# A change to a kernel

A Trainium2 kernel in Tile for eight cores. Each change is traced through the code before it is run; then its result is given, and at the end why.

## The inputs

From the reference program:

~~~python
kernel_name = 'mk_decoder_postln_d1_seqx_r8_bb0b5a'
~~~

The reference program's inputs, by name, type and shape, before any split over the cores:

~~~text
x: bfloat16 [16, 128, 128]
ctx_1024: bfloat16 [16, 128, 128]
L0_attn_Wq: bfloat16 [128, 128]
L0_attn_bq: bfloat16 [128]
L0_attn_Wk: bfloat16 [128, 128]
L0_attn_bk: bfloat16 [128]
L0_attn_Wv: bfloat16 [128, 128]
L0_attn_bv: bfloat16 [128]
L0_attn_Wo: bfloat16 [128, 128]
L0_attn_bo: bfloat16 [128]
L0_attn_Weq: bfloat16 [128, 128]
L0_attn_beq: bfloat16 [128]
L0_attn_Wek: bfloat16 [128, 128]
L0_attn_bek: bfloat16 [128]
L0_attn_amp_w: bfloat16 [16, 128]
L0_attn_amp_b: bfloat16 [16]
L0_attn_ph_w: bfloat16 [16, 128]
L0_attn_ph_b: bfloat16 [16]
L0_attn_mix_w: bfloat16 [16, 8, 8]
L0_attn_mix_b: bfloat16 [16, 8]
L0_attn_ln_g: bfloat16 [128]
L0_attn_ln_b: bfloat16 [128]
L0_xattn_Wq: bfloat16 [128, 128]
L0_xattn_bq: bfloat16 [128]
L0_xattn_Wk: bfloat16 [128, 128]
L0_xattn_bk: bfloat16 [128]
L0_xattn_Wv: bfloat16 [128, 128]
L0_xattn_bv: bfloat16 [128]
L0_xattn_Wo: bfloat16 [128, 128]
L0_xattn_bo: bfloat16 [128]
L0_ffn_gate_w: bfloat16 [16, 128]
L0_ffn_w1: bfloat16 [16, 128, 64]
L0_ffn_w3: bfloat16 [16, 128, 64]
L0_ffn_w2: bfloat16 [16, 64, 128]
~~~

## The kernel

This version passes the check below.

~~~python
from contextlib import ExitStack
import ml_dtypes
import numpy as np
from concourse import mybir
from concourse.libnrt import PhysicalAddress, get_dma_mask_from_physical, logical_to_physical_core_id
BF = mybir.dt.bfloat16
FH = mybir.dt.float16
F32 = mybir.dt.float32
I32 = mybir.dt.int32
ALU = mybir.AluOpType
AF = mybir.ActivationFunctionType
ET = mybir.EngineType
P = 128
H = 16
HD = 8
ISC = float(1.0 / np.sqrt(8.0))
RHI = 1e25
RT = float(np.sqrt(128.0))
R130 = float(np.sqrt(128.0 / 130.0))
def input_shard_spec():
    s = (("core_a", "core_b", "hbm"), None, None)
    return {"x": s, "ctx_1024": s}
def _tables():
    p = np.arange(P)
    mask4 = ((p[:, None] % 32) // 8 == np.arange(4)[None, :]).astype(np.float32)
    blk = ((p[:, None] // 8) == np.arange(H)[None, :]).astype(np.float32)
    sel = np.zeros((P, 8, P), np.float32)
    for a in range(8):
        for q in range(P):
            sel[2 * a + q // 64, a, q] = 1.0
    pos = 2 * (p % 64) + p // 64
    dec = 0.5 * np.exp(-0.1 * np.abs(pos[:, None] - pos[None, :]).astype(np.float32))
    bf = ml_dtypes.bfloat16
    return np.concatenate([mask4, blk], axis=1).astype(bf), sel.reshape(P, 1024).astype(bf), dec.astype(np.float32)
def _eps_cols():
    e = np.sqrt(64e-5)
    a = np.float16(e)
    return float(a), float(np.float16(e - float(a)))
def kernel(tc, ins, outs):
    nc = tc.nc
    out = outs[0]
    V, S, G, T = nc.vector, nc.scalar, nc.gpsimd, nc.tensor
    tb_np, sel_np, dec_np = _tables()
    tb_d = nc.inline_tensor(tb_np, name="c_tb")
    sel_d = nc.inline_tensor(sel_np, name="c_sel")
    dec_d = nc.inline_tensor(dec_np, name="c_dec")
    with (
        tc.sbuf_pool(name="const", bufs=1) as cp,
        tc.sbuf_pool(name="work", bufs=1) as wp,
        tc.sbuf_pool(name="exps", bufs=8) as ep,
        tc.psum_pool(name="sc", bufs=4) as scp,
        tc.psum_pool(name="mm", bufs=4) as mp,
        tc.manual_schedule(),
        ExitStack() as stack,
    ):
        def row(ap):
            return ap.rearrange("(o p) -> o p", o=1)
        def col(ap):
            return ap.rearrange("(p o) -> p o", o=1)
        A = lambda k: ins["L0_attn_" + k]
        X = lambda k: ins["L0_xattn_" + k]
        def load(eng, name, shape, src, dt=BF):
            t = cp.tile(shape, dt, name=name)
            eng.dma_start(out=t[:], in_=src)
            return t
        S.preload_act_table_set("silu_and_others")
        br = cp.tile([P, 160], BF, name="br")
        V.memset(br[:], 0.0)
        ones = cp.tile([P, 256], BF, name="ones")
        V.memset(ones[:], 1.0)
        apb = br[:, 0:32]
        xvrow = br[:, 32:160]
        sp, gp = nc.sync, nc.gpsimd
        x_sb = load(sp, "x_sb", [P, 2, P], ins["x"][:, :, :].rearrange("b t d -> t b d"))
        ident = cp.tile([P, P], BF, name="ident")
        G.memset(ident[:], 1.0)
        G.affine_select(out=ident[:], in_=ident[:], pattern=[[-1, P]], compare_op=ALU.is_equal, fill=0.0, base=0, channel_multiplier=1)
        Weq = load(gp, "Weq", [P, P], A("Weq")[:, :])
        tb = load(gp, "tb", [P, 20], tb_d[:, :])
        Wek = load(sp, "Wek", [P, P], A("Wek")[:, :])
        beq = load(gp, "beq", [P, 1], col(A("beq")[:]))
        bek = load(gp, "bek", [P, 1], col(A("bek")[:]))
        Wk = load(sp, "Wk", [P, P], A("Wk")[:, :])
        Wq = load(sp, "Wq", [P, P], A("Wq")[:, :])
        apw = cp.tile([32, P], BF, name="apw")
        sp.dma_start(out=apw[0:16, :], in_=A("amp_w")[:, :])
        sp.dma_start(out=apw[16:32, :], in_=A("ph_w")[:, :])
        gp.dma_start(out=apb[0:1, 0:16], in_=row(A("amp_b")[:]))
        gp.dma_start(out=apb[0:1, 16:32], in_=row(A("ph_b")[:]))
        bqc = load(gp, "bqc", [P, 1], col(A("bq")[:]))
        mixn = load(sp, "mixn", [P, HD], A("mix_w").rearrange("h o d -> (h o) d"))
        dec = load(sp, "dec", [P, P], dec_d[:, :], F32)
        Wv = load(sp, "Wv", [P, P], A("Wv")[:, :])
        rv = cp.tile([P, 256], BF, name="rv")
        bd = cp.tile([P, H, HD], BF, name="bd")
        G.tensor_tensor(bd[:], mixn[:].unsqueeze(1).to_broadcast([P, H, HD]), tb[:, 4:20].unsqueeze(2).to_broadcast([P, H, HD]), ALU.mult)
        G.tensor_copy(rv[:, 0:P], ident[:])
        bvc = load(gp, "bvc", [P, 1], col(A("bv")[:]))
        mbc = load(gp, "mbc", [P, 1], A("mix_b")[:, :].rearrange("h (d o) -> (h d) o", o=1))
        Wo = load(sp, "Wo", [P, P], A("Wo")[:, :])
        c_sb = load(sp, "c_sb", [P, 2, P], ins["ctx_1024"][:, :, :].rearrange("b t d -> t b d"))
        xWk = load(sp, "xWk", [P, P], X("Wk")[:, :])
        xWv = load(sp, "xWv", [P, P], X("Wv")[:, :])
        lnb = load(sp, "lnb", [P, P], row(A("ln_b")[:]).to_broadcast([P, P]))
        lng = load(sp, "lng", [P, P], row(A("ln_g")[:]).to_broadcast([P, P]))
        xWq = load(sp, "xWq", [P, P], X("Wq")[:, :])
        xWo = load(sp, "xWo", [P, P], X("Wo")[:, :])
        gw = load(sp, "gw", [16, P], ins["L0_ffn_gate_w"][:, :])
        boc = load(sp, "boc", [P, 1], col(A("bo")[:]))
        xbqc = load(sp, "xbqc", [P, 1], col(X("bq")[:]))
        sp.dma_start(out=xvrow[0:1, :], in_=row(X("bv")[:]))
        xboc = load(sp, "xboc", [P, 1], col(X("bo")[:]))
        w2 = load(sp, "w2", [P, 8, P], ins["L0_ffn_w2"][:, :, :].rearrange("(a e) i o -> (e i) a o", e=2))
        sel = load(sp, "sel", [P, 8, P], sel_d[:, :].rearrange("e (a q) -> e a q", a=8))
        w1 = load(sp, "w1", [P, 16, 64], ins["L0_ffn_w1"][:, :, :].rearrange("e h i -> h e i"))
        w3 = load(sp, "w3", [P, 16, 64], ins["L0_ffn_w3"][:, :, :].rearrange("e h i -> h e i"))
        pid = cp.tile([P, P], BF, name="pid")
        V.tensor_copy(pid[:].rearrange("p (s t) -> p s t", s=2), ident[:].rearrange("p (t s) -> p s t", s=2))
        nhz = cp.tile([P, 2], F32, name="nhz")
        V.memset(nhz[:, 0:1], -0.5)
        V.memset(nhz[:, 1:2], 0.0)
        nhalf = nhz[:, 0:1]
        vaug = wp.tile([P, 2, H, 9], FH, name="vaug")
        V.memset(vaug[:, :, :, 8:9], 1.0)
        v2aug = wp.tile([P, 2, H, 9], FH, name="v2aug")
        V.memset(v2aug[:, :, :, 8:9], 1.0)
        ea, eb = _eps_cols()
        epsc = cp.tile([P, 2], FH, name="epsc")
        V.memset(epsc[:], 0.0)
        for r, e in ((0, ea), (32, eb)):
            V.memset(epsc[r : r + 1, 0:1], e)
            V.memset(epsc[r : r + 1, 1:2], -e)
        em = [wp.tile([P, P], BF, name=f"em{b}") for b in range(2)]
        for b in range(2):
            V.memset(em[b][:], 0.0)
        every = wp.tile([64, 2, 8, 256], BF, name="every")
        FILL = {"s0": 2, "s1": 8, "x10": 15, "x11": 1, "c0": 2, "c1": 2, "x20": 2, "x21": 1, "ctx1": 6, "gpt1": 6, "q20": 4, "q21": 3}
        def warm(ap, n):
            for _ in range(n):
                T.matmul(ap, lhsT=ones[:, 0:P], rhs=ones[:, 0:P], start=True, stop=True, skip_group_check=True)
        def warmt(ap, n):
            idn = identh if ap.dtype == FH else ident
            for _ in range(n):
                T.transpose(ap, idn[:], idn[:])
        def tps(srcs, name="ps_t", dt=BF, idn=None):
            ps = mp.tile([P, len(srcs), P], dt, name=name, tag="mm")
            for i, s in enumerate(srcs):
                T.transpose(ps[:, i, : s.shape[0]], s, ident[: s.shape[0], : s.shape[0]])
            return ps
        def flat(t):
            return t.rearrange("p a b -> p (a b)")
        identh = cp.tile([P, P], FH, name="identh")
        V.tensor_copy(identh[:], ident[:])
        cen = cp.tile([P, P], BF, name="cen")
        V.tensor_scalar(cen[:], ident[:], -1.0 / P, None, ALU.add)
        cenh = cp.tile([P, P], FH, name="cenh")
        V.tensor_scalar(cenh[:], ident[:], -1.0 / P, None, ALU.add)
        xT = cp.tile([P, 2, P], BF, name="xT")
        xTf = flat(xT[:])
        psx = mp.tile([P, 2, P], F32, name="psx", tag="mm")
        warm(psx[:, 0, :], 16)
        for b in range(2):
            T.matmul(psx[:, b, :], lhsT=x_sb[:, b, :], rhs=pid[:], start=True, stop=True)
        V.tensor_copy(xT[:], psx[:])
        wA = cp.tile([P, 2, P], BF, name="wA")
        peq = scp.tile([P, 256], F32, name="peq", tag="sc")
        pek = scp.tile([P, 256], F32, name="pek", tag="sc")
        ps = mp.tile([P, 2, P], BF, name="ps_t", tag="mm")
        T.transpose(ps[:, 0, :], Wek[:], ident[:])
        warm(peq[:, 0:P], 3)
        T.transpose(ps[:, 1, :], Weq[:], ident[:])
        S.copy(wA[:], ps[:])
        maskrep = cp.tile([P, 4, P], FH, name="maskrep")
        V.tensor_copy(maskrep[:], tb[:, 0:4].unsqueeze(2).to_broadcast([P, 4, P]))
        warm(peq[:, 0:P], 5)
        for i, t in ((1, peq), (0, pek)):
            T.matmul(t[:], lhsT=wA[:, i, :], rhs=xTf, start=True, stop=True, skip_group_check=True)
        ekT = wp.tile([P, 256], FH, name="ekT")
        eqT = wp.tile([P, 256], FH, name="eqT")
        qT = wp.tile([P, 256], FH, name="qT")
        kT = wp.tile([P, 256], FH, name="kT")
        eqm = [wp.tile([P, 4, P], FH, name=f"eqm{b}") for b in range(2)]
        qm = [wp.tile([P, 4, P], FH, name=f"qm{b}") for b in range(2)]
        q2m = [wp.tile([P, 4, P], FH, name=f"q2m{b}") for b in range(2)]
        def masked(eng, dst, src):
            eng.tensor_tensor(dst[:], src.unsqueeze(1).to_broadcast([P, 4, P]), maskrep[:], ALU.mult)
        S.activation(eqT[:], peq[:], AF.Identity, bias=beq[:])
        wA2 = cp.tile([P, 2, P], BF, name="wA2")
        ps = tps([Wk[:], Wq[:]])
        S.activation(ekT[:], pek[:], AF.Identity, bias=bek[:])
        S.copy(wA2[:], ps[:])
        masked(V, eqm[0], eqT[:, 0:P])
        ps = tps([apw[:]])
        apT = cp.tile([P, 32], BF, name="apT")
        S.copy(apT[:], ps[:, 0, 0:32])
        pk_ = mp.tile([P, 256], F32, name="pk_", tag="mm")
        pq_ = mp.tile([P, 256], F32, name="pq_", tag="mm")
        mmp = [mp, "mm"]
        sct = {}
        ctxt = {}
        def hslice(j):
            return slice(32 * j, 32 * j + 32)
        def E(b, j):
            sc = scp.tile([P, 4, P], F32, name="sc", tag="sc")
            sct[b, j] = sc
            T.matmul(sc[:], lhsT=ekT[hslice(j), b * P : b * P + P], rhs=eqm[b][hslice(j)], start=True, stop=False, skip_group_check=True)
        def M(b, j):
            sc = sct[b, j]
            V.tensor_tensor(sc[:], sc[:], dec[:].unsqueeze(1).to_broadcast([P, 4, P]), ALU.mult)
        exs = {}
        def SM(b, j):
            sc = sct[b, j]
            T.matmul(sc[:], lhsT=kT[hslice(j), b * P : b * P + P], rhs=qm[b][hslice(j)], start=False, stop=True, skip_group_check=True)
        def EX(b, j):
            ex = ep.tile([P, 4, P], BF, name="ex")
            exs[b, j] = ex
            S.activation(ex[:], sct[b, j][:], AF.Exp, scale=ISC)
        def AVn(b):
            ctxt[b] = mmp[0].tile([P, H, 9], F32, name="ctx", tag=mmp[1])
        def AV(b, j, va):
            for h in range(4):
                T.matmul(ctxt[b][:, 4 * j + h, :], lhsT=exs[b, j][:, h, :], rhs=va[:, b, 4 * j + h, :], start=True, stop=True)
        def CS(b, js=range(4)):
            for j in js:
                sc = scp.tile([P, 4, P], F32, name="sc", tag="sc")
                T.matmul(sc[:], lhsT=k2T[hslice(j), b * P : b * P + P], rhs=q2m[b][hslice(j)], start=True, stop=True, skip_group_check=True)
                sct[b, j] = sc
        def CX(b, j):
            ex = ep.tile([P, 4, P], BF, name="ex")
            exs[b, j] = ex
            S.activation(ex[:], sct[b, j][:], AF.Exp, scale=ISC)
        rall = wp.tile([P, 4, H], F32, name="rall")
        t12 = wp.tile([P, 2, 2, H, HD], F32, name="t12")
        D = {}
        def n1(b, slot, name):
            ctx = ctxt[b]
            r = rall[:, slot, :]
            V.reciprocal(r, ctx[:, :, 8:9].rearrange("p h o -> p (h o)"))
            cn = wp.tile([P, H, HD], FH, name="cn_" + name)
            V.tensor_tensor(cn[:], ctx[:, :, 0:8], r.unsqueeze(2).to_broadcast([P, H, HD]), ALU.mult)
            D["cn", name] = cn
        def nT(name):
            pt = mmp[0].tile([P, P], FH, name="pt", tag=mmp[1])
            if mmp[1] == "mm":
                warmt(pt[:], FILL.get(name, 0))
            T.transpose(pt[:], D["cn", name][:].rearrange("p h d -> p (h d)"), identh[:])
            D["pt", name] = pt
        def n2(name, eng=None):
            ct = wp.tile([P, P], FH, name="ct_" + name)
            (S.copy if eng is S else V.tensor_copy)(ct[:], D["pt", name][:])
            D["ct", name] = ct
        def opre(name, res_l, res_r, bc, pool=None, tag=None):
            po = (pool or mmp[0]).tile([P, 130], F32, name="po", tag=tag or mmp[1])
            T.matmul(po[:, 128:130], lhsT=ones[:, 0:P], rhs=epsc[:], start=True, stop=True, skip_group_check=True)
            T.matmul(po[:, 0:P], lhsT=res_l, rhs=res_r, start=True, stop=False, skip_group_check=True)
            T.matmul(po[:, 0:P], lhsT=bc[:].to_broadcast([P, P]), rhs=cen[:], start=False, stop=False, skip_group_check=True)
            D["po", name] = po
        def opr(name, wo):
            T.matmul(D["po", name][:, 0:P], lhsT=D["ct", name][:], rhs=wo, start=False, stop=True, skip_group_check=True)
        def rstd(name):
            po = D["po", name]
            junk = wp.tile([P, 130], BF, name="jk_" + name)
            ss = wp.tile([P, 1], F32, name="ss_" + name)
            S.activation(junk[:], po[:], AF.Square, accum_out=ss[:])
            rs = wp.tile([P, 1], F32, name="rs_" + name)
            G.tensor_tensor(rs[:], ss[:], nhalf, ALU.pow)
            D["rs", name] = rs
        def rstd2(name, ks=range(3)):
            if 0 in ks:
                st = D["st", name] = wp.tile([P, 6], F32, name="st_" + name)
                V.bn_stats(st[:], D["po", name][:])
            if 1 in ks:
                mv = D["mv", name] = wp.tile([P, 2], F32, name="mv_" + name)
                V.bn_aggr(mv[:], D["st", name][:])
            if 2 in ks:
                rs = D["rs", name] = wp.tile([P, 1], F32, name="rs_" + name)
                G.tensor_tensor(rs[:], D["mv", name][:, 1:2], nhalf, ALU.pow)
        x1T = wp.tile([P, 2, P], FH, name="x1T")
        x2T = wp.tile([P, 2, P], FH, name="x2T")
        res = wp.tile([P, 2, P], BF, name="res")
        def z1(b):
            z = wp.tile([P, P], F32, name=f"z{b}")
            V.tensor_tensor(z[:], D["po", f"s{b}"][:, 0:P], lngs[:], ALU.mult)
            D["z", b] = z
        def z2(b):
            z = D["z", b]
            V.scalar_tensor_tensor(z[:], z[:], D["rs", f"s{b}"][:], xb[:, b, :], ALU.mult, ALU.add)
        def z3(b):
            st = wp.tile([P, 6], F32, name=f"st{b}")
            V.bn_stats(st[:], D["z", b][:])
            D["st", b] = st
        def z4(b):
            mv = wp.tile([P, 2], F32, name=f"mv{b}")
            V.bn_aggr(mv[:], D["st", b][:])
            D["mv", b] = mv
        def z5(b):
            r2 = wp.tile([P, 1], F32, name=f"r2{b}")
            ve = wp.tile([P, 1], F32, name=f"ve{b}")
            V.tensor_scalar(ve[:], D["mv", b][:, 1:2], 1e-5, None, ALU.add)
            G.tensor_tensor(r2[:], ve[:], nhalf, ALU.pow)
            D["r2", b] = r2
        def x1n(b):
            x1 = wp.tile([P, P], FH, name=f"x1{b}")
            V.tensor_scalar(x1[:], D["z", b][:], D["mv", b][:, 0:1], D["r2", b][:], ALU.subtract, ALU.mult)
            pt = mmp[0].tile([P, P], FH, name="pt", tag=mmp[1])
            if mmp[1] == "mm":
                warmt(pt[:], FILL.get(f"x1{b}", 0))
            T.transpose(pt[:], x1[:], identh[:])
            D["pt", f"x1{b}"] = pt
        def x1t(b):
            V.tensor_copy(x1T[:, b, :], D["pt", f"x1{b}"][:])
            pq2 = mmp[0].tile([P, P], F32, name="pq2", tag=mmp[1])
            if mmp[1] == "mm":
                warm(pq2[:], FILL.get(f"q2{b}", 0))
            T.matmul(pq2[:], lhsT=xWqT[:], rhs=x1T[:, b, :], start=True, stop=True)
            D["pq2", b] = pq2
        def q2(b):
            V.scalar_tensor_tensor(q2m[b][:], D["pq2", b][:].unsqueeze(1).to_broadcast([P, 4, P]), xbqc[:], maskrep[:], ALU.add, ALU.mult)
        def x2n(b):
            x2 = wp.tile([P, P], FH, name=f"x2{b}")
            V.tensor_scalar(x2[:], D["po", f"c{b}"][:, 0:P], D["rs", f"c{b}"][:], R130, ALU.mult, ALU.mult)
            pt = mmp[0].tile([P, P], FH, name="pt", tag=mmp[1])
            if mmp[1] == "mm":
                warmt(pt[:], FILL.get(f"x2{b}", 0))
            T.transpose(pt[:], x2[:], identh[:])
            D["pt", f"x2{b}"] = pt
        def x2t(b):
            V.tensor_copy(x2T[:, b, :], D["pt", f"x2{b}"][:])
        def g1(b):
            pl = mmp[0].tile([P, 16], F32, name="pl", tag=mmp[1])
            T.matmul(pl[:], lhsT=x2T[:, b, :], rhs=gwT[:], start=True, stop=True)
            m8 = wp.tile([P, 8], F32, name=f"m8{b}")
            V.max(m8[:], pl[:])
            t = wp.tile([P, 16], F32, name=f"t{b}")
            S.activation(t[:], pl[:], AF.Tanh, scale=-1.0, bias=m8[:, 0:1])
            D["g", b] = (pl, m8, t)
        def g2(b, k):
            pl, m8, t = D["g", b]
            if k == 0:
                D["dn", b] = wp.tile([P, 16], F32, name=f"dn{b}")
                D["ev", b] = wp.tile([P, 16], F32, name=f"ev{b}")
                D["sm", b] = wp.tile([P, 1], F32, name=f"sm{b}")
            dn, ev, sm = D["dn", b], D["ev", b], D["sm", b]
            if k == 0:
                V.tensor_scalar(dn[:], t[:], 1.0, None, ALU.add)
            elif k == 1:
                V.reciprocal(dn[:], dn[:])
            elif k == 2:
                V.scalar_tensor_tensor(dn[:], t[:], 1.0, dn[:], ALU.subtract, ALU.mult)
            elif k == 3:
                V.scalar_tensor_tensor(ev[:], pl[:], m8[:, 3:4], dn[:], ALU.is_ge, ALU.mult, accum_out=sm[:])
            elif k == 4:
                V.reciprocal(sm[:], sm[:])
            else:
                V.tensor_scalar(em[b][:, 0:16], ev[:], sm[:], None, ALU.mult)
        def g3a(b):
            pt = mmp[0].tile([P, P], BF, name="pt", tag=mmp[1])
            if mmp[1] == "mm":
                warmt(pt[:], FILL.get(f"gpt{b}", 0))
            T.transpose(pt[:], em[b][:], ident[:])
            D["gpt", b] = pt
        def g3b(b):
            scT = wp.tile([P, P], BF, name=f"scT{b}")
            V.tensor_copy(scT[:], D["gpt", b][:])
            D["scT", b] = scT
        def gu(b, c, n):
            t = scp.tile([P, 4, P], F32, name=n, tag="sc")
            D[n, b, c] = t
            w = w1 if n == "g" else w3
            for k in range(4):
                a = 4 * c + k
                T.matmul(t[:, k, :], lhsT=w[:, 2 * a : 2 * a + 2, :].rearrange("p e i -> p (e i)"), rhs=x2T[:, b, :], start=True, stop=True)
        def silu(b, c):
            sg = wp.tile([P, 4, P], BF, name=f"sg{b}{c}")
            S.activation(sg[:], D["g", b, c][:], AF.Silu)
            D["sg", b, c] = sg
        def uev(b, c):
            ue = wp.tile([P, 4, P], BF, name=f"ue{b}{c}")
            S.copy(ue[:], D["u", b, c][:])
            D["ue", b, c] = ue
        def mulu(b, c, eng=V):
            sg = D["sg", b, c]
            u = D["ue", b, c] if ("ue", b, c) in D else D["u", b, c]
            eng.tensor_tensor(sg[:], sg[:], u[:], ALU.mult)
        def pbm(b, c):
            pb = mmp[0].tile([P, 4, P], F32, name="pb", tag=mmp[1])
            for k in range(4):
                T.matmul(pb[:, k, :], lhsT=sel[:, 4 * c + k, :], rhs=D["scT", b][:], start=True, stop=True)
            D["pb", b, c] = pb
        def actm(b, c):
            act = wp.tile([P, 4, P], BF, name=f"act{b}{c}")
            V.tensor_tensor(act[:], D["sg", b, c][:], D["pb", b, c][:], ALU.mult)
            D["act", b, c] = act
        def fpre(b, po=None):
            po = po or mmp[0].tile([P, 130], F32, name="po", tag=mmp[1])
            T.matmul(po[:, 128:130], lhsT=ones[:, 0:P], rhs=epsc[:], start=True, stop=True, skip_group_check=True)
            T.matmul(po[:, 0:P], lhsT=x2T[:, b, :], rhs=cenh[:], start=True, stop=False, skip_group_check=True)
            D["po", f"f{b}"] = po
        def w2m(b, c):
            po = D["po", f"f{b}"]
            for k in range(4):
                T.matmul(po[:, 0:P], lhsT=D["act", b, c][:, k, :], rhs=w2c[:, 4 * c + k, :], start=False, stop=c == 1 and k == 3, skip_group_check=True)
        def fin(b):
            V.tensor_scalar(res[:, b, :], D["po", f"f{b}"][:, 0:P], D["rs", f"f{b}"][:], RT, ALU.mult, ALU.mult)
        def send(b):
            recv = cc.sems[b]
            for arm in tc.SwitchCoreId([ET.Pool], n=128):
                rank = arm.logical % 8
                base = arm.logical - rank
                phys = [logical_to_physical_core_id(base + r, arm.node_id_4, trn_type="TRN2") for r in range(8)]
                masks = [get_dma_mask_from_physical(p, phys[0]) for p in phys]
                pa = PhysicalAddress.from_phys(phys[0])
                for i in range(2):
                    cc.remote_dma(every[:, b, rank, i * P : i * P + P], res[64 * i : 64 * i + 64, b, :], remote_sem=recv,
                                  pid=pa.pnc, routing_id=pa.rid, dma_engine_mask=masks[rank])
                if rank == 0:
                    cc.wait_inc(recv, 2 * sum(bin(m).count("1") for m in masks), acquire=[every[:]])
            ov = out[:, :, :].rearrange("(r b) (p s) d -> b p r (s d)", b=2, s=2)
            st = (nc.scalar if b else nc.sync).dma_start(out=ov[b], in_=every[:, b])
            if b == 1:
                tc.declare_no_dep(st.ins, D["store"], reason="the two stores write disjoint rows of out")
            D["store"] = st.ins
        def guard():
            ok = wp.tile([P, 64], BF, name="ok")
            lo = wp.tile([P, 64], BF, name="lo")
            rf = rall[:].rearrange("p s h -> p (s h)")
            G.tensor_scalar(lo[:], rf, 1e-30, None, ALU.is_ge)
            G.tensor_scalar(ok[:], rf, RHI, None, ALU.is_le)
            G.tensor_tensor(ok[:], ok[:], lo[:], ALU.mult)
            D["ok"] = ok
        def guard2():
            pc = mp.tile([1, 64], F32, name="pc", tag="mm")
            T.matmul(pc[:], lhsT=ones[:, 0:1], rhs=D["ok"][:], start=True, stop=True)
            jk = wp.tile([1, 64], F32, name="jk_ok")
            fl = wp.tile([1, 1], F32, name="fl")
            S.activation(jk[:], pc[:], AF.Copy, accum_out=fl[:])
            D["fl"] = fl
        def softq(b, j, sc, ctx, va):
            mx = wp.tile([P, 4], F32, name="mx")
            V.tensor_reduce(mx[:], sc[:], mybir.AxisListType.X, ALU.max)
            V.tensor_scalar(mx[:], mx[:], -ISC, None, ALU.mult)
            ex = ep.tile([P, 4, P], BF, name="ex")
            for m in range(4):
                S.activation(ex[:, m, :], sc[:, m, :], AF.Exp, scale=ISC, bias=mx[:, m : m + 1])
            tp = scp.tile([P, 4, P], BF, name="tp", tag="sc")
            for m in range(4):
                T.transpose(tp[:, m, :], ex[:, m, :], ident[:])
            ext = ep.tile([P, 4, P], BF, name="ex")
            V.tensor_copy(ext[:], tp[:])
            for m in range(4):
                T.matmul(ctx[:, 4 * j + m, :], lhsT=ext[:, m, :], rhs=va[:, b, 4 * j + m, :], start=True, stop=True)
        def slow():
            mmp[0], mmp[1] = scp, "sc"
            S.preload_act_table_set("exp_and_others")
            km1 = wp.tile([P, 4, P], FH, name="km1")
            km2 = wp.tile([P, 4, P], FH, name="km2")
            q2T = wp.tile([P, P], FH, name="q2T")
            for b in range(2):
                bs = slice(b * P, b * P + P)
                ctx = flat(D["pb", 1, b][:])[:, 0:144].rearrange("p (h d) -> p h d", d=9)
                ctxt[b] = ctx
                masked(V, km1, ekT[:, bs])
                masked(V, km2, kT[:, bs])
                for j in range(4):
                    sc = scp.tile([P, 4, P], F32, name="sc", tag="sc")
                    T.matmul(sc[:], lhsT=eqT[hslice(j), bs], rhs=km1[hslice(j)], start=True, stop=False, skip_group_check=True)
                    V.tensor_tensor(sc[:], sc[:], dec[:].unsqueeze(1).to_broadcast([P, 4, P]), ALU.mult)
                    T.matmul(sc[:], lhsT=qT[hslice(j), bs], rhs=km2[hslice(j)], start=False, stop=True, skip_group_check=True)
                    softq(b, j, sc, ctx, vaug)
                n1(b, b, f"s{b}")
                nT(f"s{b}")
                n2(f"s{b}")
                opre(f"s{b}", xT[:, b, :], cen[:], boc)
                opr(f"s{b}", wOc[:])
                rstd(f"s{b}")
                z1(b)
                z2(b)
                z3(b)
                z4(b)
                z5(b)
                x1n(b)
                x1t(b)
                S.activation(q2T[:], D["pq2", b][:], AF.Identity, bias=xbqc[:])
                masked(V, km1, k2T[:, bs])
                for j in range(4):
                    sc = scp.tile([P, 4, P], F32, name="sc", tag="sc")
                    T.matmul(sc[:], lhsT=q2T[hslice(j)], rhs=km1[hslice(j)], start=True, stop=True, skip_group_check=True)
                    softq(b, j, sc, ctx, v2aug)
                n1(b, 2 + b, f"c{b}")
                nT(f"c{b}")
                n2(f"c{b}")
                opre(f"c{b}", x1T[:, b, :], cenh[:], xboc)
                opr(f"c{b}", xWoc[:])
                rstd2(f"c{b}")
                x2n(b)
                x2t(b)
            S.preload_act_table_set("silu_and_others")
            for b in range(2):
                g1(b)
                for k in range(6):
                    g2(b, k)
                g3a(b)
                g3b(b)
                fpre(b, D["po", f"f{b}"])
                for c in range(2):
                    gu(b, c, "g")
                    gu(b, c, "u")
                    silu(b, c)
                    uev(b, c)
                    mulu(b, c)
                    pbm(b, c)
                    actm(b, c)
                    w2m(b, c)
            rstd("f0")
            fin(0)
            mmp[0], mmp[1] = mp, "mm"
        pap = mp.tile([P, 2, 2, 16], F32, name="pap", tag="mm")
        psm = mp.tile([P, P], F32, name="psm", tag="mm")
        warm(psm[:], 5)
        for j in range(4):
            E(0, j)
        for b in range(2):
            o = pap[:, b].rearrange("p a h -> p (a h)")
            T.matmul(o, lhsT=xT[:, b, :], rhs=apT[:], start=True, stop=False, skip_group_check=True)
            T.matmul(o, lhsT=ones[:, 0:P], rhs=apb, start=False, stop=True, skip_group_check=True)
        T.matmul(pk_[:], lhsT=wA2[:, 0, :], rhs=xTf, start=True, stop=True, skip_group_check=True)
        T.matmul(pq_[:], lhsT=wA2[:, 1, :], rhs=xTf, start=True, stop=True, skip_group_check=True)
        T.matmul(psm[:], lhsT=bd[:].rearrange("p h d -> p (h d)"), rhs=ident[:], start=True, stop=True)
        ta = wp.tile([P, 2, 16], F32, name="ta")
        th = wp.tile([P, 2, 16], F32, name="th")
        s1 = wp.tile([P, 2, 16], F32, name="s1")
        s2 = wp.tile([P, 2, 16], F32, name="s2")
        S.activation(th[:], pap[:, :, 1, :], AF.Tanh)
        S.activation(ta[:], pap[:, :, 0, :], AF.Tanh, scale=0.5)
        S.activation(s1[:], th[:], AF.Sin, scale=3.1415925)
        S.activation(s2[:], th[:], AF.Sin, scale=3.1415925 / 2)
        S.copy(kT[:], pk_[:])
        S.activation(qT[:], pq_[:], AF.Identity, bias=bqc[:])
        S.preload_act_table_set("exp_and_others")
        M(0, 0)
        M(0, 1)
        V.tensor_copy(rv[:, P:256], psm[:])
        psv = mp.tile([P, 256], F32, name="psv", tag="mm")
        warm(psv[:, 0:P], 6)
        T.matmul(psv[:], lhsT=Wv[:], rhs=rv[:], start=True, stop=True)
        wV = cp.tile([P, 256], FH, name="wV")
        S.copy(wV[:], psv[:])
        masked(G, eqm[1], eqT[:, P:256])
        c12 = wp.tile([P, 2, 2, 16], F32, name="c12")
        aa = wp.tile([P, 2, 16], F32, name="aa")
        G.tensor_scalar(aa[:], ta[:], 1.0, 0.15, ALU.add, ALU.mult)
        G.tensor_tensor(s2[:], s2[:], s2[:], ALU.mult)
        G.tensor_scalar(s2[:], s2[:], -2.0, 1.0, ALU.mult, ALU.add)
        G.tensor_tensor(c12[:, :, 0, :], s2[:], aa[:], ALU.mult)
        G.tensor_tensor(c12[:, :, 1, :], s1[:], aa[:], ALU.mult)
        lngs = cp.tile([P, P], F32, name="lngs")
        G.tensor_scalar(lngs[:], lng[:], RT, None, ALU.mult)
        G.memset(every[:, 0].rearrange("p r f -> p (r f)").bitcast(F32), 0.0)
        masked(V, qm[0], qT[:, 0:P])
        psw = mp.tile([P, P], F32, name="psw", tag="mm")
        pvs = [mp.tile([P, 256], F32, name="pv", tag="mm") for _ in range(2)]
        def pvpre(b):
            pv = pvs[b]
            T.matmul(pv[:], lhsT=bvc[:].to_broadcast([P, P]), rhs=rv[:], start=True, stop=False, skip_group_check=True)
            T.matmul(pv[:, 128:256], lhsT=mbc[:].to_broadcast([P, P]), rhs=ident[:], start=False, stop=False, skip_group_check=True)
        def pvm(b):
            T.matmul(pvs[b][:], lhsT=xT[:, b, :], rhs=wV[:], start=False, stop=True, skip_group_check=True)
        pvpre(0)
        pvpre(1)
        SM(0, 0)
        SM(0, 1)
        warm(psw[:], 6)
        EX(0, 0)
        M(0, 2)
        M(0, 3)
        EX(0, 1)
        wB = cp.tile([P, 2, P], BF, name="wB")
        psB = mp.tile([P, 2, P], BF, name="ps_t", tag="mm")
        wOc = cp.tile([P, P], FH, name="wOc")
        T.transpose(psB[:, 0, :], xWk[:], ident[:])
        T.transpose(psB[:, 1, :], xWv[:], ident[:])
        pvm(0)
        pvm(1)
        warm(psw[:], 3)
        masked(V, qm[1], qT[:, P:256])
        def vmix1(b):
            sup = pvs[b][:, 128:256].rearrange("p (h d) -> p h d", d=8)
            for a, lo, hi, off in ((1, 1, 8, -1), (1, 0, 1, 7), (0, 0, 8, 0)):
                V.tensor_tensor(t12[:, b, a, :, lo:hi], sup[:, :, lo + off : hi + off],
                                c12[:, b, a, :].unsqueeze(2).to_broadcast([P, H, hi - lo]), ALU.mult)
            G.tensor_tensor(t12[:, b, 0], t12[:, b, 0], t12[:, b, 1], ALU.add)
        def vmix3(b):
            V.tensor_tensor(vaug[:, b, :, 0:8], pvs[b][:, 0:128].rearrange("p (h d) -> p h d", d=8), t12[:, b, 0], ALU.add)
        vmix1(0)
        SM(0, 2)
        SM(0, 3)
        EX(0, 2)
        vmix1(1)
        E(1, 0)
        EX(0, 3)
        M(1, 0)
        warm(psw[:], 7)
        E(1, 1)
        M(1, 1)
        vmix3(0)
        E(1, 2)
        warm(psw[:], 5)
        T.matmul(psw[:], lhsT=Wo[:], rhs=cen[:], start=True, stop=True)
        S.copy(wB[:], psB[:])
        SM(1, 0)
        E(1, 3)
        EX(1, 0)
        S.copy(wOc[:], psw[:])
        M(1, 2)
        SM(1, 1)
        EX(1, 1)
        M(1, 3)
        AVn(0)
        for j in range(4):
            AV(0, j, vaug)
        cT = cp.tile([P, 2, P], BF, name="cT")
        ps = tps([c_sb[:, 0, :], c_sb[:, 1, :]])
        S.copy(cT[:], ps[:])
        AVn(1)
        SM(1, 2)
        EX(1, 2)
        G.memset(every[:, 1].rearrange("p r f -> p (r f)").bitcast(F32), 0.0)
        cc = stack.enter_context(tc.collective(replica_groups=[list(range(8))], shared_outs=[every[:]], sems=2))
        SM(1, 3)
        EX(1, 3)
        n1(0, 0, "s0")
        opre("s0", xT[:, 0, :], cen[:], boc, scp, "sc")
        psb = scp.tile([P, 2, P], F32, name="psb", tag="sc")
        T.matmul(psb[:], lhsT=pid[:], rhs=x_sb[:], start=True, stop=False)
        T.matmul(psb[:], lhsT=ident[:], rhs=lnb[:].unsqueeze(1).to_broadcast([P, 2, P]), start=False, stop=True)
        xb = wp.tile([P, 2, P], F32, name="xb")
        S.copy(xb[:], psb[:])
        nT("s0")
        vmix3(1)
        n2("s0")
        warm(flat(ctxt[1][:])[:, 0:P], 7)
        opr("s0", wOc[:])
        for j in range(4):
            AV(1, j, vaug)
        rstd("s0")
        z1(0)
        n1(1, 1, "s1")
        nT("s1")
        opre("s1", xT[:, 1, :], cen[:], boc, scp, "sc")
        z2(0)
        z3(0)
        n2("s1")
        opr("s1", wOc[:])
        z4(0)
        z5(0)
        rstd("s1")
        psw = tps([xWq[:]])
        xWqT = cp.tile([P, P], BF, name="xWqT")
        S.copy(xWqT[:], psw[:, 0, :])
        pk2 = mp.tile([P, 256], F32, name="pk2", tag="mm")
        T.matmul(pk2[:], lhsT=wB[:, 0, :], rhs=flat(cT[:]), start=True, stop=True)
        k2T = wp.tile([P, 256], FH, name="k2T")
        S.copy(k2T[:], pk2[:])
        xWoc = cp.tile([P, P], FH, name="xWoc")
        psw = mp.tile([P, P], F32, name="psw", tag="mm")
        T.matmul(psw[:], lhsT=xWo[:], rhs=cen[:], start=True, stop=True)
        S.copy(xWoc[:], psw[:])
        psw = tps([gw[:]])
        gwT = cp.tile([P, 16], BF, name="gwT")
        S.activation(gwT[:], psw[:, 0, 0:16], AF.Copy, scale=0.5)
        w2j = wp.tile([P, P], BF, name="w2j")
        w2s = cp.tile([P, 8, 1], F32, name="w2s")
        for a in range(4):
            S.activation(w2j[:], w2[:, a, :], AF.Copy, scale=1.0 / P, accum_out=w2s[:, a, :])
        z1(1)
        x1n(0)
        z2(1)
        z3(1)
        x1t(0)
        z4(1)
        z5(1)
        for a in range(4, 8):
            S.activation(w2j[:], w2[:, a, :], AF.Copy, scale=1.0 / P, accum_out=w2s[:, a, :])
        q2(0)
        pv2 = mp.tile([P, 2, P], F32, name="pv2", tag="mm")
        warm(pv2[:, 0, :], 9)
        CS(0)
        x1n(1)
        for b in range(2):
            T.matmul(pv2[:, b, :], lhsT=ones[:, 0:P], rhs=xvrow, start=True, stop=False, skip_group_check=True)
            T.matmul(pv2[:, b, :], lhsT=cT[:, b, :], rhs=wB[:, 1, :], start=False, stop=True, skip_group_check=True)
        x1t(1)
        for j in range(4):
            CX(0, j)
        V.tensor_copy(v2aug[:, :, :, 0:8], pv2[:].rearrange("p b (h d) -> p b h d", d=8))
        q2(1)
        w2c = cp.tile([P, 8, P], FH, name="w2c")
        for a in range(0, 8, 2):
            G.tensor_tensor(w2c[:, a : a + 2], w2[:, a : a + 2], w2s[:, a : a + 2].to_broadcast([P, 2, P]), ALU.subtract)
        AVn(0)
        warm(flat(ctxt[0][:])[:, 0:P], 4)
        AV(0, 0, v2aug)
        AV(0, 1, v2aug)
        CS(1, range(3))
        AV(0, 2, v2aug)
        AV(0, 3, v2aug)
        CS(1, [3])
        n1(0, 2, "c0")
        opre("c0", x1T[:, 0, :], cenh[:], xboc)
        nT("c0")
        n2("c0")
        AVn(1)
        warm(flat(ctxt[1][:])[:, 0:P], 8)
        opr("c0", xWoc[:])
        CX(1, 0)
        CX(1, 1)
        CX(1, 2)
        CX(1, 3)
        S.preload_act_table_set("silu_and_others")
        rstd2("c0")
        warm(flat(ctxt[1][:])[:, 0:P], FILL["ctx1"])
        for j in range(4):
            AV(1, j, v2aug)
        n1(1, 3, "c1")
        opre("c1", x1T[:, 1, :], cenh[:], xboc)
        nT("c1")
        x2n(0)
        n2("c1")
        x2t(0)
        opr("c1", xWoc[:])
        rstd2("c1", [0])
        g1(0)
        rstd2("c1", [1, 2])
        gu(0, 0, "g")
        gu(0, 0, "u")
        silu(0, 0)
        g2(0, 0)
        g2(0, 1)
        gu(0, 1, "g")
        gu(0, 1, "u")
        uev(0, 0)
        x2n(1)
        g2(0, 2)
        g2(0, 3)
        x2t(1)
        g2(0, 4)
        g2(0, 5)
        silu(0, 1)
        g1(1)
        g3a(0)
        g3b(0)
        mulu(0, 0, G)
        gu(1, 0, "g")
        pbm(0, 0)
        g2(1, 0)
        g2(1, 1)
        g2(1, 2)
        g2(1, 3)
        actm(0, 0)
        g2(1, 4)
        g2(1, 5)
        uev(0, 1)
        mulu(0, 1, G)
        gu(1, 0, "u")
        silu(1, 0)
        g3a(1)
        g3b(1)
        gu(1, 1, "g")
        uev(1, 0)
        gu(1, 1, "u")
        pbm(0, 1)
        mulu(1, 0, G)
        guard()
        silu(1, 1)
        actm(0, 1)
        pbm(1, 0)
        fpre(0)
        w2m(0, 0)
        w2m(0, 1)
        uev(1, 1)
        mulu(1, 1)
        actm(1, 0)
        pbm(1, 1)
        rstd("f0")
        guard2()
        actm(1, 1)
        fpre(1)
        w2m(1, 0)
        w2m(1, 1)
        fin(0)
        bad = nc.values_load(D["fl"][0:1, 0:1].bitcast(I32), min_val=0, max_val=0x46000000, engines=[ET.DVE, ET.Activation, ET.PE, ET.Pool],
                             skip_runtime_bounds_check_because="a sum of 8192 flags, 0x46000000 as a float when all hold")
        with tc.If(bad < 0x46000000, preferred_fallthrough_block=False):
            slow()
        rstd("f1")
        fin(1)
        send(0)
        send(1)
~~~

## The check

Each version is built for the chip and then run in the instruction-level simulator with its race detector on. The run must end, and the outputs must be finite and agree with the reference within bounds. A version can fail by a data race, a semaphore race, a deadlock, NaN or inf, wrong values, a read of memory that it has not written, or a refusal by the build. The simulator fills memory that was never written with NaN and refuses most reads of bytes that still belong to an earlier tile. Tile gives a tile its slot at its first write; tiles of one tag take their slots in the order in which the code first writes them, while other ready work may be reordered; a deadlock over slots is found when the kernel is built. The race detector takes semaphore waits and drains, with what follows from them, as order. Queue order serves between TensorE's matmuls and transposes, except in the row-tile case below; on another engine it does not order a compute instruction's write after an earlier compute instruction's read, whatever the distance. It also counts as data races, when nothing orders them, two engines on one PSUM bank and 32-partition quadrant, reads included; two matmuls from different row tiles of one tiling mode into one bank and quadrant; and two Pool instructions in which different Q7 cores both read or both write the same 16 partitions, the cores being counted from each operand's start partition. A wait on an engine's compute instruction covers its earlier compute instructions. Most reads of SBUF or PSUM bytes last written under another tensor's name are refused, padding included.

## Change 1, to the kernel above

~~~diff
--- before.py
+++ after.py
@@ -134,7 +134,7 @@
         for b in range(2):
             V.memset(em[b][:], 0.0)
         every = wp.tile([64, 2, 8, 256], BF, name="every")
-        FILL = {"s0": 2, "s1": 8, "x10": 15, "x11": 1, "c0": 2, "c1": 2, "x20": 2, "x21": 1, "ctx1": 6, "gpt1": 6, "q20": 4, "q21": 3}
+        FILL = {"s0": 2, "s1": 8, "x10": 15, "x11": 1, "c0": 2, "c1": 2, "x20": 2, "x21": 4, "ctx1": 6, "gpt1": 6, "q20": 4, "q21": 3}
         def warm(ap, n):
             for _ in range(n):
                 T.matmul(ap, lhsT=ones[:, 0:P], rhs=ones[:, 0:P], start=True, stop=True, skip_group_check=True)
@@ -387,10 +387,15 @@
             for k in range(4):
                 T.matmul(pb[:, k, :], lhsT=sel[:, 4 * c + k, :], rhs=D["scT", b][:], start=True, stop=True)
             D["pb", b, c] = pb
-        def actm(b, c):
-            act = wp.tile([P, 4, P], BF, name=f"act{b}{c}")
-            V.tensor_tensor(act[:], D["sg", b, c][:], D["pb", b, c][:], ALU.mult)
-            D["act", b, c] = act
+        def actm(b, c, ks=range(4), src=None):
+            if ks[0] == 0:
+                D["act", b, c] = wp.tile([P, 4, P], BF, name=f"act{b}{c}")
+            k = slice(ks[0], ks[-1] + 1)
+            V.tensor_tensor(D["act", b, c][:, k], D["sg", b, c][:, k], (src or D["pb", b, c])[:, k], ALU.mult)
+        def pbev(b, c):
+            t = wp.tile([P, 4, P], BF, name=f"pbe{b}{c}")
+            S.copy(t[:], D["pb", b, c][:])
+            return t
         def fpre(b, po=None):
             po = po or mmp[0].tile([P, 130], F32, name="po", tag=mmp[1])
             T.matmul(po[:, 128:130], lhsT=ones[:, 0:P], rhs=epsc[:], start=True, stop=True, skip_group_check=True)
@@ -722,6 +727,7 @@
         for j in range(4):
             AV(1, j, v2aug)
         n1(1, 3, "c1")
+        guard()
         opre("c1", x1T[:, 1, :], cenh[:], xboc)
         nT("c1")
         x2n(0)
@@ -746,44 +752,45 @@
         g2(0, 4)
         g2(0, 5)
         silu(0, 1)
+        uev(0, 1)
+        mulu(0, 0, G)
+        mulu(0, 1, G)
         g1(1)
+        gu(1, 0, "g")
         g3a(0)
         g3b(0)
-        mulu(0, 0, G)
-        gu(1, 0, "g")
-        pbm(0, 0)
+        silu(1, 0)
+        gu(1, 0, "u")
+        uev(1, 0)
         g2(1, 0)
         g2(1, 1)
         g2(1, 2)
+        pbm(0, 0)
+        pbm(0, 1)
         g2(1, 3)
-        actm(0, 0)
+        actm(0, 0, range(2))
         g2(1, 4)
+        actm(0, 0, range(2, 4))
         g2(1, 5)
-        uev(0, 1)
-        mulu(0, 1, G)
-        gu(1, 0, "u")
-        silu(1, 0)
+        mulu(1, 0, G)
+        gu(1, 1, "g")
+        silu(1, 1)
+        gu(1, 1, "u")
+        uev(1, 1)
         g3a(1)
         g3b(1)
-        gu(1, 1, "g")
-        uev(1, 0)
-        gu(1, 1, "u")
-        pbm(0, 1)
-        mulu(1, 0, G)
-        guard()
-        silu(1, 1)
+        mulu(1, 1, G)
+        pbm(1, 0)
         actm(0, 1)
-        pbm(1, 0)
+        actm(1, 0)
+        pbm(1, 1)
         fpre(0)
         w2m(0, 0)
         w2m(0, 1)
-        uev(1, 1)
-        mulu(1, 1)
-        actm(1, 0)
-        pbm(1, 1)
+        pbe = pbev(1, 1)
         rstd("f0")
         guard2()
-        actm(1, 1)
+        actm(1, 1, src=pbe)
         fpre(1)
         w2m(1, 0)
         w2m(1, 1)
~~~

### Trace

1. The diff, in order.
   - `FILL["x21"]` goes from 1 to 4: three more dummy transposes into the `pt` of `x2n(1)` (tag "mm").
   - `actm` gains `ks` and `src`. It makes `act{b}{c}` only when `ks[0] == 0`, and works on `[:, k]`.
   - `pbev(b, c)` is new: a ScalarE copy from a "mm" bank to a new SBUF tile `pbe11`, [P,4,P] bf16.
   - `guard()` moves up to just after `n1(1, 3, "c1")`.
   - The tail is reordered: `uev`, `mulu`, `gu`, `silu`, `pbm`, `actm` and `fpre` change places. `actm(0, 0)` is split in two, `mulu(1, 1)` goes to Pool, and `actm(1, 1)` takes `pbe`.

2. Fill count. `warmt` picks `identh` for the FH `pt`, and the real transpose follows in TensorE order and overwrites all [P,P]. Four dummies leave the same bytes as one.

3. `actm`. For `actm(0, 0, range(2))`, `ks[0]` is 0, so the tile is made and k = 0:2. For `range(2, 4)`, `ks[0]` is 2, the tile is kept and k = 2:4. Together they fill all four blocks before `w2m(0, 0)` reads any. The default gives 0:4. Can `src or D["pb", b, c]` misjudge a tile's truth? `po = po or mmp[0].tile(...)` in `fpre` already takes a tile on its left in `slow()`, so tiles count as true; a missing `src` falls through to `pb`. Shapes match on both sides.

4. `pbev`. ScalarE reads fp32 PSUM and writes bf16 SBUF, which is legal. Does rounding hurt? Each `pb` element is a one-hot row of `sel` times `scT`, a bf16 value, so bf16 holds it exactly. `pbm(1, 1)` writes the whole bank before the copy in the code. Copy needs no special table; the Trainium skill's ScalarE page counts it among the functions in every set. The tile adds 1024 bytes per partition. The large tiles printed (`every` 8192, four weights of 2048 or so, a dozen 1 KiB activations among them) are far below 208 KiB.

5. `guard()` early. It reads all of `rall`, [P,4,16]. Writers: `n1(0, 0, ...)`, `n1(1, 1, ...)`, `n1(0, 2, ...)`, `n1(1, 3, ...)`, slots 0 to 3, the last on the line just above. So no slot is unwritten. `rall` is next written in `slow()`, which depends on the guard's result through `fl`. `ok` stays in its own tile until the matmul in `guard2`. On Pool, all three instructions start at partition 0, so each Q7 core keeps its own partitions. The reads of `lo` and `ok` close as ordinary tracked dependencies.

6. Tag "sc", four slots. Order of first writes after the CS tiles: g00, u00, g01, u01, g10, u10, g11, u11.
   - g10 can take g00's slot, released by `silu(0, 0)`.
   - u10 can take u00's, released by `uev(0, 0)`.
   - g11 can take g01's, released by `silu(0, 1)`.
   - u11 can take u01's, released by `uev(0, 1)`, now placed directly after `silu(0, 1)`.
   Each release precedes its claimant in the code. With `uev` run first, `mulu` finds `ue` in `D`, so it does not hold the `u` bank.

7. Does Pool ever meet PSUM? `mulu(0, 0, G)` follows `uev(0, 0)`, `mulu(0, 1, G)` follows `uev(0, 1)`, `mulu(1, 0, G)` follows `uev(1, 0)`, and `mulu(1, 1, G)` follows `uev(1, 1)`. Every one takes the `("ue", b, c) in D` branch, SBUF bf16. Each `sg` comes from an earlier `silu`, and each `actm` on it stands later.

8. Tag "mm", four slots, where a deadlock could arise. New order from the middle: pl1, gpt0, pb00, pb01, gpt1, pb10, pb11, po_f0, pc, po_f1.
   - Before gpt0, `po_c1` and pl0 have had their last reads (`x2n(1)`, `g2(0, 3)`), as has `pt` of x21 (`x2t(1)`).
   - At pb01: pl1, pb00 and pb01 live, gpt0 released by `g3b(0)`. Three live.
   - At gpt1: `g2(1, 3)` has released pl1 and the second half of `actm(0, 0)` has released pb00. pb01 and gpt1 live.
   - At pb10: pb01, gpt1 released by `g3b(1)`, pb10.
   - At pb11: at most pb01, pb10, pb11; `actm(0, 1)` stands before it and releases pb01.
   - At po_f0: pb10, pb11, po_f0.

9. Are pb10 and pb11 really free after their `actm` or `pbev`? No: `ctx = flat(D["pb", 1, b][:])` in `slow()` uses both again, and `fpre(b, D["po", f"f{b}"])` uses po_f0 and po_f1. So pb10, pb11 and po_f0 live through the `If`. Then pc is the fourth slot; its only reader, the activation in `guard2`, comes before `fpre(1)`, so po_f1 takes pc's slot. Exactly four, with no wait on a later instruction. The old order ended with the same long-lived set, its pb11 merely claimed after po_f0.

10. Queue cycles. V runs `actm(0, 0, ...)` after `pbm(0, 0)` in the code; that matmul needs `scT` from `g3b(0)`, earlier still. `g3a(1)` follows `g2(1, 5)`. ScalarE's `pbev` follows `pbm(1, 1)`, and V's last `actm` follows `pbev` and `mulu(1, 1, G)`. Every dependence and every slot release found points backwards in the code, so these queues cannot form a ring.

11. Bank conflicts. pb00 and pb01 are separate tiles, one 2 KiB bank each; V reads pb00 while TensorE may write pb01, in different banks. pb11 is now read by ScalarE alone in the main path; V's `actm(1, 1)` no longer touches it. The write into that bank in `slow()` comes after the branch on `fl`, and the ScalarE read is an earlier access of the same tile. Does po_f0 accumulate cleanly? Its group has its bank to itself: `start=True` in `fpre`, then eight adds, stop at c = 1, k = 3. Nothing else is written there in between.

12. `slow()` with the new helpers. It calls `actm(b, c)` with defaults, after `pbm` sets a fresh `D["pb", b, c]`. The first loop's use of `D["pb", 1, b]` precedes that overwrite. The single-slot `act`, `sg` and `ue` tiles are remade there, and their main-path readers, up to `w2m(1, 1)`, stand before the `If`. `pbe11` is not remade.

13. Weighing. No fault was found. The riskiest new access is the ScalarE read of pb11, whose bank `slow()` later reuses; `pbe = pbev(1, 1)` sits after `pbm(1, 1)` and before the branch, which closes it. Next is the four-slot count at po_f1, closed by the read of pc in `guard2`. The forecast is that the version passes, with some doubt left for builder details not printed.

Verdict before the run: it passes the check (chance of passing: 90 in 100).

### Result

The version passed the check.

## Why change 1 passed

A near version read memory that it had not written, or went out of bounds:

~~~text
concourse.bass_interp.WorkerFailure: Worker process crashed during simulation: 1 (exit code 1), 2 (exit code 1), 3 (exit code 1), 4 (exit code 1), 5 (exit code 1), 6 (exit code 1), 7 (exit code 1), 8 (exit code 1)
Worker 1 raised RuntimeError: Attempt to read data for sbuf tensor rall_279 (id: 68) accessed memory that's partially uninitialized
(The other workers' errors are in this exception's `raised`, and on stderr.)
~~~

From that version to this one:

~~~diff
--- before.py
+++ after.py
@@ -724,9 +724,9 @@
         S.preload_act_table_set("silu_and_others")
         rstd2("c0")
-        guard()
         warm(flat(ctxt[1][:])[:, 0:P], FILL["ctx1"])
         for j in range(4):
             AV(1, j, v2aug)
         n1(1, 3, "c1")
+        guard()
         opre("c1", x1T[:, 1, :], cenh[:], xboc)
         nT("c1")
~~~

The riskiest move is `guard()`, lifted from the tail to the line after `n1(1, 3, "c1")`. Its first two instructions read all 64 columns of `rall` through `rf`, four slots of 16. The code writes slot 0 in `n1(0, 0, "s0")`, slot 1 in `n1(1, 1, "s1")`, slot 2 in `n1(0, 2, "c0")` and slot 3 only in `n1(1, 3, "c1")`.

Here the call that holds that last `V.reciprocal(r, ...)` stands directly above `guard()`. Tile therefore sees the write first in the traced code and orders Pool's read after it.

The near version has `guard()` after `rstd2("c0")`, before that `n1`, so slot 3 (columns 48 to 63) has no earlier write. A read placed before its writer in the code gets no dependence on it. The message fits: `rall_279` is "partially uninitialized". It does not name the instruction; likely it is `G.tensor_scalar(lo[:], rf, ...)` or the `ok` one after it, since only that block moved.

The deciding rule, that most reads of never-written bytes are refused, comes from the check and the message. The bank that the new `pbev(1, 1)` reads is written first by `pbm(1, 1)`.

On a chip. No chip run of this version is shown, and a pass in the simulator leaves that open.

The trace in hindsight. Step 5 decided it: it lists the four writers of `rall`, with slot 3 written "on the line just above", which is exactly the line whose order the near version reverses. The last step ranked the read of pb11 as the riskiest instead, though step 5 had already closed the real one. Recounted, one phrase is too strong: step 11 gives po_f0's group its bank "to itself", while the `epsc` matmul in `fpre` also writes columns 128 and 129 of that bank. That matmul comes before the group's `start=True`, so the conclusion stands. The rest holds: the eight "sc" tiles and their releases, the "mm" order, and the four tiles held at the branch (pb10, pb11, po_f0, po_f1) all match the code. Step 4 gave a rough space sum, and the pass settles that the added 1024 bytes fit. It also settles the doubt about builder details for this build; which order the scheduler chose is not shown.

To carry over. When a check that reads a whole shared tile is moved earlier, list the writer of every slice of that tile and confirm that the last one still precedes the read in the code.
